# A change to a kernel

A Trainium2 kernel in raw Bass. Each change is traced through the code before it is run; then its result is given, and at the end why.

## The inputs

From the reference program:

~~~python
kernel_name = 'mk_xattn_ffn_d2_seqx_r4_843b65'
~~~

The reference program's inputs, by name, type and shape:

~~~text
x: float32 [2, 512, 256]
ctx_1024: float32 [2, 1024, 256]
fside_Bx16xSxS2_0: float32 [2, 16, 512, 1024]
fside_SxS2_0: float32 [512, 1024]
mask_1x1xSxS2_bk1: bool [1, 1, 512, 1024]
mask_BxS2_bf0: bool [2, 1024]
L0_xattn_Wq: float32 [256, 256]
L0_xattn_bq: float32 [256]
L0_xattn_Wk: float32 [256, 256]
L0_xattn_bk: float32 [256]
L0_xattn_Wv: float32 [256, 256]
L0_xattn_bv: float32 [256]
L0_xattn_Wo: float32 [256, 256]
L0_xattn_bo: float32 [256]
L0_ffn_router_w: float32 [256, 8]
L0_ffn_w0_kernel: float32 [8, 256, 1368]
L0_ffn_w1_kernel: float32 [8, 256, 1368]
L0_ffn_wo_kernel: float32 [8, 1368, 256]
L1_xattn_Wq: float32 [256, 256]
L1_xattn_bq: float32 [256]
L1_xattn_Wk: float32 [256, 256]
L1_xattn_bk: float32 [256]
L1_xattn_Wv: float32 [256, 256]
L1_xattn_bv: float32 [256]
L1_xattn_Wo: float32 [256, 256]
L1_xattn_bo: float32 [256]
L1_ffn_conf_w: float32 [8, 256]
L1_ffn_conf_b: float32 [8]
L1_ffn_gate_w: float32 [8, 1024, 256]
L1_ffn_up_w: float32 [8, 1024, 256]
L1_ffn_down_w: float32 [8, 256, 1024]
L1_ffn_wealth: float32 [8]
~~~

## The kernel

This version passes the check below. Parts that the changes do not touch are left out, as marked.

~~~python
from contextlib import ExitStack, contextmanager
import concourse.bass as bass
from concourse import mybir
F32 = mybir.dt.float32
BF16 = mybir.dt.bfloat16
U8 = mybir.dt.uint8
U32 = mybir.dt.uint32
I32 = mybir.dt.int32
ALU = mybir.AluOpType
ACT = mybir.ActivationFunctionType
AX = mybir.AxisListType
P = 128
# ... lines 13 to 16 left out
DT = D // P
# ... lines 18 to 22 left out
E1, I1 = 8, 1024
TILES = 2 * TOK // P + E1 - 1
# ... lines 25 to 276 left out
def k_stack(pr, sp, l, i, b):
    for r in range(6):
        sp.dma_start(pr.K[b][r * DH:(r + 1) * DH, bass.ds(i % 2, 1)].rearrange("d o h k -> d (o h) k"),
                     pr.t["k_scr"][l, K_PARTS[r], bass.ds(i * (HG * DH), HG * DH), b * SK:(b + 1) * SK]
                     .rearrange("(h d) k -> d h k", h=HG)).then_inc(pr.load[l][b], 16)
def q_stack(pr, sp, l, i, b):
    for r in range(6):
        sp.dma_start(pr.Q[b][r * DH:(r + 1) * DH, bass.ds(i % 2, 1)].rearrange("d o h k -> d (o h) k"),
                     pr.t["q_scr"][l, Q_PARTS[r], bass.ds(i * (HG * DH), HG * DH), b * SQ:(b + 1) * SQ]
# ... lines 286 to 403 left out
def attend(pr, l, m):
    nc, t = pr.nc, pr.t
    with pr.stage() as c:
# ... lines 407 to 441 left out
        with nc.Block() as block:
# ... lines 443 to 473 left out
            def _(pool):
                nc.gpsimd.memset(mpart[:], 1.0).then_inc(init, 1)
                def values(u, i, b):
                    pool.wait_ge(evac_done, u + 1)
                    passed(pool, pool_step)
                    nc.gpsimd.tensor_copy(V[b][:, :, :, 0:DH],
                                          m.vals[:, b * KT:(b + 1) * KT, bass.ds(i * (HG * DH), HG * DH)]
# ... lines 481 to 501 left out
                def cut_mask(kt):
                    x = cols[:, bass.ds(kt, 1)].rearrange("p o q -> p (o q)")
                    part = [cparts[:, k, bass.ds(kt, 1)].rearrange("p o q -> p (o q)") for k in range(3)]
# ... lines 505 to 522 left out
                def unit(i, b, has_next):
                    if has_next:
# ... lines 525 to 537 left out
            def _(pe):
                pe.sem_inc(pv_done, 2)
                def stack(X, rows, k, h, cols):
                    return X[0:rows, bass.ds(k, 1), h, cols].rearrange("r o c -> r (o c)")
# ... lines 542 to 553 left out
                def col_scores(u, i, b, kt, hp):
                    n = u * 16 + kt * 2 + hp
                    slot = hp
                    pe.wait_ge(exp_done, n + 1)
                    for e in range(2):
                        h = 2 * hp + e
                        mm = pe.matmul(st_ps[:, 2 * slot + e], stack(K[b], ROWS, i % 2, h, slice(kt * P, (kt + 1) * P)),
                                       stack(Q[b], ROWS, i % 2, h, slice(0, SQ)),
                                       start=True, stop=False)
                        if l == 0:
                            mm = pe.matmul(st_ps[:, 2 * slot + e], pr.ident_bf[:], m.bias_hi[:, kt], start=False, stop=True)
                        else:
                            for j in range(4):
                                mm = pe.matmul(st_ps[32 * j:32 * j + 32, 2 * slot + e], pr.ident3[:],
# ... lines 568 to 584 left out
                def unit(i, b, has_next):
                    u = i * 2 + b
                    un, nb = nxt(i, b)
                    for kt in range(KT):
                        jobs = list(a_jobs(kt)) if has_next else []
                        if kt == 0 and has_next:
# ... lines 591 to 602 left out
                        if kt == TURN_AT and has_next:
                            turn_max(un, nb, 0)
                    if has_next:
# ... lines 606 to 611 left out
            def _(act):
# ... lines 613 to 615 left out
                def max_row(u, i, b, c2):
                    act.wait_ge(mt_done, u * 2 + c2 + 1)
                    nc.scalar.activation(Q[b][STACK:ROWS, bass.ds(i % 2, 1), 2 * c2:2 * c2 + 2].rearrange("p o h q -> p (o h q)"),
# ... lines 619 to 621 left out
                def unit(i, b, has_next):
                    u = i * 2 + b
                    un, nb = nxt(i, b)
                    for kt in range(KT):
# ... lines 626 to 631 left out
                        if kt == TURN_AT and has_next:
                            max_row(un, i + b, nb, 0)
                    if has_next:
                        max_row(un, i + b, nb, 1)
                    act.wait_ge(pv_done, u * 8 + KT + 2)
                    nc.scalar.activation(m.out[:, bass.ds(i, 1), b], o_ps[:, 0], ACT.Copy).then_inc(evac_done, 1)
                units(act, unit)
            @block.vector
            def _(dve):
# ... lines 641 to 658 left out
                def unit(i, b, has_next):
                    u = i * 2 + b
                    un, nb = nxt(i, b)
                    for kt in range(KT):
                        if has_next:
# ... lines 664 to 767 left out
def moe_capacity(pr):
# ... lines 769 to 771 left out
    with pr.stage() as c:
# ... lines 773 to 862 left out
                    def link(ins):
                        count[0] += 1
                        ins.then_inc(g_step, 1)
                        dve.wait_ge(g_step, count[0])
# ... lines 867 to 926 left out
        with nc.Block() as block:
# ... lines 928 to 945 left out
            def _(pe):
                with pe.Fori(0, E0 // 2) as i:
                    for s in range(2):
                        e = i * 2 + s
                        pe.wait_ge(w_in[s], i * 64 + 64)
                        for j, (h0, hn) in enumerate(HJ):
                            if j >= 4:
                                pe.wait_ge(hid_done, e * NJ + j - 3)
                            for w, off in ((w0[s], 0), (w1[s], 256)):
                                for k in range(DT):
                                    mm = pe.matmul(h_ps[0:hn, j % 4, off:off + 256], w[:, k, h0:h0 + hn],
                                                   ein[:, k, bass.ds(e, 1)],
# ... lines 958 to 987 left out
            def _(dve):
                nc.vector.memset(eout[:, :, :, 0:1], 0.0).then_inc(e_copied, 2)
                with dve.Fori(0, E0 // 2) as i:
                    for s in range(2):
# ... lines 992 to 997 left out
                        nc.vector.tensor_copy(eout[:, bass.ds(e, 1)].rearrange("p o r m -> p (o r m)"),
# ... lines 999 to 1003 left out
def moe_top2(pr):
    nc, t = pr.nc, pr.t
    with pr.stage() as c:
        wg = pr.sb(c, "wg", [P, 2, DT, I1], F32)
# ... lines 1008 to 1012 left out
        table = pr.sb(c, "tile_table", [P, 2 * TILES + E1], I32)
        w_in = [pr.sem(f"w1_in{s}") for s in range(2)]
        def load_weights(sp, e, s):
            sp.dma_start(wg[:, s], t["gateT"][e].rearrange("(t p) i -> p t i", p=P)).then_inc(w_in[s], 16)
            sp.dma_start(wu[:, s], t["upT"][e].rearrange("(t p) i -> p t i", p=P)).then_inc(w_in[s], 16)
            sp.dma_start(wd[:, s], t["downT"][e].rearrange("(t p) d -> p t d", p=P)).then_inc(w_in[s], 16)
        with pr.stage() as c1:
            norm = NormSteps(pr, c1, "fn1")
            cw = pr.sb(c1, "conf_w", [P, DT, E1], F32)
            cb = pr.sb(c1, "conf_b", [P, E1], F32)
            wealth = pr.sb(c1, "wealth", [P, E1], F32)
            g3 = lambda name: pr.sb(c1, name, [P, NT, E1], F32)
            g2 = lambda name: pr.sb(c1, name, [P, NT], F32)
            g1 = lambda name: pr.sb(c1, name, [P, E1], F32)
# ... lines 1027 to 1031 left out
            count, tiles, end, start = g1("count"), g1("tiles"), g1("end"), g1("start")
# ... lines 1033 to 1047 left out
            with nc.Block() as block:
# ... lines 1049 to 1053 left out
                    load_weights(sp, 0, 0)
                    load_weights(sp, 1, 1)
                    sp.wait_ge(norm.s_y, NT)
                    sp.dma_start(t["y_scr"].rearrange("(t p) d -> p t d", p=P), pr.y[:]).then_inc(y_out, 16)
                    sp.wait_ge(y_out, 16)
                @block.gpsimd
                def _(pool):
                    g = nc.gpsimd
                    loose = dict(allow_small_or_imprecise_dtypes=True)
                    g.iota(steps[:], pattern=[[P, 8]], base=0, channel_multiplier=0, **loose).then_inc(iota_done, 1)
                    g.iota(line[:], pattern=[[1, P]], base=0, channel_multiplier=0, **loose).then_inc(iota_done, 1)
                    g.iota(token[:], pattern=[[P, NT]], base=0, channel_multiplier=1, **loose).then_inc(iota_done, 1)
                    norm.pool(pool)
                @block.tensor
                def _(pe):
                    norm.tensor(pe, tps)
                    pe.wait_ge(c_in, 48)
                    pe.wait_ge(norm.s_yT, NT // 2)
                    for g in range(NT):
                        for k in range(DT):
                            mm = pe.matmul(rps[:, 0, g * E1:(g + 1) * E1], pr.yT[:, k, g * P:(g + 1) * P], cw[:, k],
                                           start=(k == 0), stop=(k == DT - 1))
                    mm.then_inc(l_ready, 1)
                    pe.wait_ge(c_done, 1)
                    flat = chosen[:].rearrange("p g e -> p (g e)")
                    pe.matmul(rps[:, 1, 0:NT * E1], pr.lower[:], flat, start=True, stop=True)
                    pe.matmul(rps[:, 2, 0:NT * E1], pr.ones[:], flat, start=True, stop=True).then_inc(r_ready, 1)
                    pe.wait_ge(hot_done, 1)
                    for n in range(2 * NT):
                        mm = pe.matmul(ips[:, 0, 0:TILES], hot_row[:, n], hot_tile[:, n],
                                       start=(n == 0), stop=(n == 2 * NT - 1))
                    mm.then_inc(i_ready, 1)
                @block.scalar
                def _(act):
                    norm.scalar(act, tps)
                    act.wait_ge(z_done, 1)
                    nc.scalar.activation(bids[:], bids[:], ACT.Sigmoid).then_inc(sig_done, 1)
                    act.wait_ge(diff_done, 1)
                    nc.scalar.activation(low[:], low[:], ACT.Exp).then_inc(exp_done, 1)
                @block.vector
                def _(dve):
                    v = nc.vector
                    n_links = [0]
                    def link(ins):
                        n_links[0] += 1
                        ins.then_inc(b_step, 1)
                        dve.wait_ge(b_step, n_links[0])
                    wide = lambda a: a.unsqueeze(2).broadcast_to([P, NT, E1])
                    by_e = lambda a: a.unsqueeze(1).broadcast_to([P, NT, E1])
                    def best(src, value, one_hot):
                        link(v.tensor_reduce(value[:], src[:], AX.X, ALU.max))
                        link(v.tensor_tensor(tmp[:], src[:], wide(value[:]), ALU.is_equal))
                        link(v.tensor_tensor(tmp[:], tmp[:], by_e(pr.desc[:]), ALU.mult))
                        link(v.tensor_reduce(low[:], tmp[:], AX.X, ALU.max))
                        link(v.tensor_tensor(one_hot[:], by_e(pr.desc[:]), wide(low[:]), ALU.is_equal))
                    norm.vector(dve)
                    dve.wait_ge(l_ready, 1)
                    v.tensor_tensor(bids[:], rps[:, 0, 0:NT * E1].rearrange("p (g e) -> p g e", g=NT), by_e(cb[:]),
                                    ALU.add).then_inc(z_done, 1)
                    dve.wait_ge(sig_done, 1)
                    link(v.tensor_tensor(bids[:], bids[:], by_e(wealth[:]), ALU.mult))
                    best(bids, top[0], one[0])
                    link(v.tensor_scalar(tmp[:], one[0][:], -1.0, 1.0, ALU.mult, ALU.add))
                    link(v.tensor_tensor(rest[:], bids[:], tmp[:], ALU.mult))
                    link(v.scalar_tensor_tensor(out=rest[:], in0=one[0][:], scalar=-BIG, in1=rest[:],
                                                op0=ALU.mult, op1=ALU.add))
                    best(rest, top[1], one[1])
                    v.tensor_tensor(chosen[:], one[0][:], one[1][:], ALU.add).then_inc(c_done, 1)
                    v.tensor_tensor(low[:], top[1][:], top[0][:], ALU.subtract).then_inc(diff_done, 1)
                    dve.wait_ge(exp_done, 1)
                    link(v.tensor_scalar(slot_f[:], low[:], 1.0, None, ALU.add))
                    link(v.reciprocal(share[0][:], slot_f[:]))
                    link(v.tensor_tensor(share[1][:], low[:], share[0][:], ALU.mult))
                    dve.wait_ge(r_ready, 1)
                    link(v.memset(count[:], 0.0))
                    for g in range(NT):
                        link(v.tensor_tensor(rank[:, g], rps[:, 1, g * E1:(g + 1) * E1], count[:], ALU.add))
                        link(v.tensor_tensor(count[:], count[:], rps[:, 2, g * E1:(g + 1) * E1], ALU.add))
                    dve.wait_ge(iota_done, 3)
                    grid = big[:, 0:E1]
                    link(v.tensor_tensor(grid, count[:].unsqueeze(2).broadcast_to([P, E1, 8]),
                                         steps[:].unsqueeze(1).broadcast_to([P, E1, 8]), ALU.is_gt))
                    link(v.tensor_reduce(tiles[:], grid, AX.X, ALU.add))
                    link(v.tensor_copy(end[:, 0:1], tiles[:, 0:1]))
                    for e in range(1, E1):
                        link(v.tensor_tensor(end[:, e:e + 1], end[:, e - 1:e], tiles[:, e:e + 1], ALU.add))
                    link(v.tensor_tensor(start[:], end[:], tiles[:], ALU.subtract))
                    link(v.tensor_tensor(big[:, :, 0:7], end[:, 0:7].unsqueeze(1).broadcast_to([P, TILES, 7]),
                                         line[:, 0:TILES].unsqueeze(2).broadcast_to([P, TILES, 7]), ALU.is_le))
                    link(v.tensor_reduce(expert[:], big[:, :, 0:7], AX.X, ALU.add))
                    link(v.tensor_tensor(big[:, :, 0:4], expert[:].unsqueeze(2).broadcast_to([P, TILES, 4]),
                                         line[:, 1:8:2].unsqueeze(1).broadcast_to([P, TILES, 4]), ALU.is_equal))
                    link(v.tensor_reduce(odd[:], big[:, :, 0:4], AX.X, ALU.add))
                    link(v.tensor_copy(table[:, 0:TILES], odd[:]))
                    link(v.tensor_scalar(table[:, TILES:2 * TILES], expert[:], 1.0, None, ALU.add))
                    link(v.tensor_scalar(table[:, 2 * TILES:], end[:], 1.0, None, ALU.add))
                    for k in range(2):
                        link(v.tensor_tensor(tmp[:], one[k][:], rank[:], ALU.mult))
                        link(v.tensor_reduce(place[:], tmp[:], AX.X, ALU.add))
                        link(v.tensor_tensor(tmp[:, :, 0:7], place[:].unsqueeze(2).broadcast_to([P, NT, 7]),
                                             steps[:, 1:8].unsqueeze(1).broadcast_to([P, NT, 7]), ALU.is_ge))
                        link(v.tensor_reduce(full[:], tmp[:, :, 0:7], AX.X, ALU.add))
                        link(v.tensor_tensor(tmp[:], one[k][:], by_e(start[:]), ALU.mult))
                        link(v.tensor_reduce(tile_no[:], tmp[:], AX.X, ALU.add))
                        link(v.scalar_tensor_tensor(out=slot_f[:], in0=tile_no[:], scalar=float(P), in1=place[:],
                                                    op0=ALU.mult, op1=ALU.add))
                        link(v.tensor_copy(slots[:, k], slot_f[:]))
                        link(v.tensor_tensor(tile_no[:], tile_no[:], full[:], ALU.add))
                        link(v.scalar_tensor_tensor(out=place_k[k][:], in0=full[:], scalar=-float(P), in1=place[:],
                                                    op0=ALU.mult, op1=ALU.add))
                        link(v.tensor_tensor(hot_row[:, k * NT:(k + 1) * NT],
                                             place_k[k][:].unsqueeze(2).broadcast_to([P, NT, P]),
                                             line[:].unsqueeze(1).broadcast_to([P, NT, P]), ALU.is_equal))
                        mine = hot_tile[:, k * NT:(k + 1) * NT]
                        link(v.tensor_tensor(mine, tile_no[:].unsqueeze(2).broadcast_to([P, NT, TILES]),
                                             line[:, 0:TILES].unsqueeze(1).broadcast_to([P, NT, TILES]), ALU.is_equal))
                        ins = v.tensor_tensor(mine, mine, token[:].unsqueeze(2).broadcast_to([P, NT, TILES]), ALU.mult)
                        if k == 0:
                            link(ins)
                    ins.then_inc(hot_done, 1)
                    dve.wait_ge(i_ready, 1)
                    link(v.tensor_copy(rows[:], ips[:, 0, 0:TILES]))
        now = pr.sb(c, "rows_now", [P, 2], U32)
        xg = pr.sb(c, "xg", [P, 2, D], F32)
        xgT = pr.sb(c, "xg_T", [P, DT, P], F32)
        silu = pr.sb(c, "silu", [P, 2, 512], F32)
        prod = pr.sb(c, "silu_up", [P, 2, 512], F32)
        prodT = pr.sb(c, "silu_up_T", [P, 8, P], F32)
        y_all = pr.sb(c, "y_all", [P, TILES, D], F32)
        back = pr.sb(c, "y_back", [P, NT, 2, D], F32)
        gu_ps = pr.banks(c, "gu_ps", 4)
        tr_ps = pr.banks(c, "pt_ps", 2)
        xt_ps = pr.banks(c, "xt_ps", 1)
        y_ps = pr.banks(c, "y2_ps", 1)
        xg_in = [pr.sem(f"xg_in{s}") for s in range(2)]
        ready, pool_step, now_done, xt_ready, xT_done = (
            pr.sem(x) for x in ("weights_ready", "pool_step", "now_done", "xt_ready", "xT_done"))
        g_ready, u_ready, silu_done, prod_done, tr_ready = (
            pr.sem(x) for x in ("g_ready", "u_ready", "silu_done", "prod_done", "tr_ready"))
        pT_done = [pr.sem("pT_done0"), pr.sem("pT_done1")]
        y_ready, y_copied, y_sent, x_done = (pr.sem(x) for x in ("y2_ready", "y2_copied", "y2_sent", "x2_done"))
        back_in = [pr.sem(f"back_in{g}") for g in range(NT)]
        def tiles_of(eng, tile):
            with eng.Fori(0, TILES // 2) as i:
                for s in range(2):
                    tile(i * 2 + s, i, s, True)
            tile(TILES - 1, TILES // 2, 0, False)
        with nc.Block() as block:
            @block.sync
            def _(sp):
                def arrived(n, s):
                    sp.wait_ge(w_in[s], n * 48 + 48)
                    sp.sem_inc(ready, 1)
                arrived(0, 0)
                with sp.Fori(1, E1 // 2) as i:
                    for s in range(2):
                        last = sp.value_load(table[0:1, bass.ds(i * 2 + s - 2 + 2 * TILES, 1)], min_val=1, max_val=TILES + 1)
                        sp.wait_ge(y_ready, last)
                        load_weights(sp, i * 2 + s, s)
                        arrived(i - 1 + s, 1 - s)
                arrived(E1 // 2 - 1, 1)
            @block.gpsimd
            def _(pool):
                def fetch(T, s):
                    pool.wait_ge(xt_ready, T + 1)
                    pool.sem_inc(pool_step, 1)
                    nc.gpsimd.tensor_copy(now[:, s:s + 1], rows[:, bass.ds(T, 1)]).then_inc(now_done, 1)
                    pool.wait_ge(now_done, T + 1)
                    pool.sem_inc(pool_step, 1)
                    pool.indirect_dma_start(out=xg[:, s], out_offset=None, in_=t["y_scr"],
                                            in_offset=bass.IndirectOffsetOnAxis(ap=now[:, s:s + 1], axis=0),
                                            bounds_check=TOK - 1).then_inc(xg_in[s], 16)
                tiles_of(pool, lambda T, i, s, has_next: fetch(T, s))
                pool.wait_ge(y_sent, 16 * TILES)
                for g in range(NT):
                    for k in range(2):
                        pool.indirect_dma_start(out=back[:, g, k], out_offset=None, in_=t["row_scr"],
                                                in_offset=bass.IndirectOffsetOnAxis(ap=slots[:, k, g:g + 1], axis=0),
                                                bounds_check=TILES * P - 1).then_inc(back_in[g], 16)
            @block.tensor
            def _(pe):
                pe.sem_inc(xt_ready, 2)
                pe.sem_inc(y_ready, 1)
                def turn_x(T, i, s):
                    pe.wait_ge(xg_in[s], i * 16 + 16)
                    for k in range(DT):
                        mm = pe.transpose(xt_ps[:, 0, k * P:(k + 1) * P], xg[:, s, k * P:(k + 1) * P], pr.ident[:])
                    mm.then_inc(xt_ready, 1)
                def up(w, slot, bank, h, done):
                    for k in range(DT):
                        mm = pe.matmul(gu_ps[:, bank], xgT[:, k], w[:, bass.ds(slot, 1), k, h * 512:(h + 1) * 512],
                                       start=(k == 0), stop=(k == DT - 1))
                    mm.then_inc(done, 1)
                def turn_prod(T, h):
                    pe.wait_ge(prod_done, T * 2 + h + 3)
                    for j in range(4):
                        mm = pe.transpose(tr_ps[:, h, j * P:(j + 1) * P], prod[:, h, j * P:(j + 1) * P], pr.ident[:])
                    mm.then_inc(tr_ready, 1)
                def down(T, slot, h):
                    pe.wait_ge(pT_done[h], T + 1)
                    if h == 0:
                        pe.wait_ge(y_copied, T + 1)
                    for j in range(4 * h, 4 * h + 4):
                        mm = pe.matmul(y_ps[:, 0, 0:D], prodT[:, j], wd[:, bass.ds(slot, 1), j],
# ... lines 1258 to 1281 stand in the diff
                def tile(T, i, s, has_next):
                    for h in range(2):
                        act.wait_ge(g_ready, T * 2 + h + 1)
                        nc.scalar.activation(silu[:, h], gu_ps[:, 2 * h], ACT.Silu).then_inc(silu_done, 1)
                    act.wait_ge(tr_ready, T * 2 + 2)
                    nc.scalar.activation(prodT[:, 4:8], tr_ps[:, 1].rearrange("p (j n) -> p j n", j=4),
                                         ACT.Copy).then_inc(pT_done[1], 1)
                    act.wait_ge(y_ready, T + 2)
                    nc.scalar.activation(y_all[:, bass.ds(T, 1)], y_ps[:, 0, 0:D], ACT.Copy).then_inc(y_copied, 1)
                    act.wait_ge(y_copied, T + 2)
                    act.dma_start(t["row_scr"][bass.ds(T * P, P)], y_all[:, bass.ds(T, 1)]
                                  .rearrange("p o d -> p (o d)")).then_inc(y_sent, 16)
                act.sem_inc(y_copied, 1)
                tiles_of(act, tile)
            @block.vector
            def _(dve):
                def turn_x_out(T):
                    dve.wait_ge(xt_ready, T + 3)
                    nc.vector.tensor_copy(xgT[:], xt_ps[:, 0, 0:D].rearrange("p (k n) -> p k n", k=DT)).then_inc(xT_done, 1)
                def multiply(T, h):
                    dve.wait_ge(silu_done, T * 2 + h + 1)
                    dve.wait_ge(u_ready, T * 2 + h + 1)
                    nc.vector.tensor_tensor(prod[:, h], silu[:, h], gu_ps[:, 2 * h + 1], ALU.mult).then_inc(prod_done, 1)
                def tile(T, i, s, has_next):
                    multiply(T, 0)
                    dve.wait_ge(tr_ready, T * 2 + 1)
                    nc.vector.tensor_copy(prodT[:, 0:4], tr_ps[:, 0].rearrange("p (j n) -> p j n", j=4)).then_inc(pT_done[0], 1)
                    multiply(T, 1)
                    if has_next:
                        turn_x_out(T + 1)
                nc.vector.memset(prod[:, :, 0:1], 0.0).then_inc(prod_done, 2)
                turn_x_out(0)
                tiles_of(dve, tile)
                for g in range(NT):
                    dve.wait_ge(back_in[g], 32)
                    for k in range(2):
                        nc.vector.scalar_tensor_tensor(out=pr.x[:, g], in0=back[:, g, k], scalar=share[k][:, g:g + 1],
                                                       in1=pr.x[:, g], op0=ALU.mult, op1=ALU.add).then_inc(x_done, 1)
                        dve.wait_ge(x_done, 2 * g + k + 1)
def main_program(nc, t, stages=99):
    with ExitStack() as ctx:
        pr = Prog(nc, t)
        pr.x = pr.sb(ctx, "x_tok", [P, NT, D], F32)
        pr.y = pr.sb(ctx, "y_tok", [P, NT, D], F32)
        pr.yT = pr.sb(ctx, "y_T", [P, DT, TOK], F32)
        pr.ident = pr.sb(ctx, "ident", [P, P], F32)
        pr.ident_bf = pr.sb(ctx, "ident_bf", [P, P], BF16)
        pr.ident3 = pr.sb(ctx, "ident3", [3 * 32, 32], BF16)
        pr.K = [pr.sb(ctx, f"k_stack{b}", [P, 2, HG, SK], BF16) for b in range(B)]
        pr.Q = [pr.sb(ctx, f"q_stack{b}", [P, 2, HG, SQ], BF16) for b in range(B)]
        pr.load = [[pr.sem(f"kq_in{l}{b}") for b in range(B)] for l in range(2)]
        pr.V = [pr.sb(ctx, f"v_unit{b}", [P, KT, HG, 32], F32) for b in range(B)]
        pr.lower = pr.sb(ctx, "lower", [P, P], F32)
        pr.ones = pr.sb(ctx, "ones", [P, P], F32)
        pr.desc = pr.sb(ctx, "desc", [P, 8], F32)
        pr.place = pr.sb(ctx, "place", [P, CAP], F32)
        attention_layer(pr, 0)
        if stages >= 2:
            moe_capacity(pr)
        if stages >= 3:
            attention_layer(pr, 1)
        if stages >= 4:
            moe_top2(pr)
        x_out = pr.sem("x_out")
        with nc.Block() as block:
            @block.sync
            def _(sp):
                sp.dma_start(t["out"].rearrange("(t p) d -> p t d", p=P), pr.x[:]).then_inc(x_out, 16)
                sp.wait_ge(x_out, 16)
def laid_out(v):
    import numpy as np
    a = {k: np.asarray(x) for k, x in v.items()}
    T = lambda x: np.ascontiguousarray(np.swapaxes(x, -1, -2))
    flag = lambda x: np.ascontiguousarray(x).view(np.uint32)
    t = {
        "x": a["x"].reshape(TOK, D),
        "ctxT": T(a["ctx_1024"].reshape(B * SK, D)),
        "mask": flag(a["mask_1x1xSxS2_bk1"].reshape(SQ, SK)),
        "maskT": flag(T(a["mask_1x1xSxS2_bk1"].reshape(SQ, SK))),
        "amask": a["fside_SxS2_0"],
# ... lines 1362 to 1399 left out
~~~

## The check

Each version is built for the chip and then run in the instruction-level simulator with its race detector on. The run must end, and the outputs must be finite and agree with the reference within bounds. A version can fail by a data race, a semaphore race, a deadlock, NaN or inf, wrong values, a read of memory that it has not written, or a refusal by the build. The simulator fills memory that was never written with NaN and refuses most reads of bytes that still belong to an earlier tile.

## Change 1, to the kernel above

~~~diff
--- before.py
+++ after.py
@@ -1258,24 +1258,32 @@
                                        start=(j == 0), stop=(j == 7))
                     if h == 1:
                         mm.then_inc(y_ready, 1)
-                def tile(T, i, s, has_next):
-                    slot = pe.value_load(table[0:1, bass.ds(T, 1)], min_val=0, max_val=1)
+                slot_reg = [pe.alloc_register(f"weight_slot{s}") for s in range(2)]
+                def start(T, s):
+                    pe.reg_load(slot_reg[s], table[0:1, bass.ds(T, 1)])
                     need = pe.value_load(table[0:1, bass.ds(T + TILES, 1)], min_val=1, max_val=E1)
                     pe.wait_ge(ready, need)
                     pe.wait_ge(xT_done, T + 1)
                     pe.wait_ge(prod_done, T * 2 + 1)
-                    up(wg, slot, 0, 0, g_ready)
+                    up(wg, slot_of(s), 0, 0, g_ready)
+                def slot_of(s):
+                    return pe.snap(slot_reg[s], min_val=0, max_val=1)
+                def tile(T, i, s, has_next):
+                    slot = slot_of(s)
                     up(wu, slot, 1, 0, u_ready)
                     pe.wait_ge(prod_done, T * 2 + 2)
                     up(wg, slot, 2, 1, g_ready)
                     turn_prod(T, 0)
                     up(wu, slot, 3, 1, u_ready)
                     down(T, slot, 0)
+                    if has_next:
+                        turn_x(T + 1, i + s, 1 - s)
                     turn_prod(T, 1)
                     if has_next:
-                        turn_x(T + 1, i + s, 1 - s)
+                        start(T + 1, 1 - s)
                     down(T, slot, 1)
                 turn_x(0, 0, 0)
+                start(0, 0)
                 tiles_of(pe, tile)
             @block.scalar
             def _(act):
~~~

### Trace

1. The diff in order.
   - `slot = pe.value_load(...)` becomes two registers, `slot_reg[s]`, filled by `reg_load` in the new `start(T, s)`.
   - `start` also takes `need`, the waits on `ready`, `xT_done` and `prod_done`, and `up(wg, ..., 0, 0, g_ready)` into `gu_ps` bank 0.
   - `slot_of(s)` snaps the register.
   - `turn_x(T + 1, ...)`, which writes `xt_ps`, moves ahead of `turn_prod(T, 1)`.
   - `start(T + 1, 1 - s)` is placed before `down(T, slot, 1)`.
   - `start(0, 0)` runs before the loop.

2. Registers. T=0 loads register 0 and tile 0 snaps it. `start(1, 1)` fills register 1, so `slot` of tile 0 keeps its value for `down(0, slot, 1)`. Tile 1 uses s=1 and fills register 0 for tile 2. The last tile, TILES-1, has s=0; its predecessor has s=1 and fills register 0. `slot_of` is defined before `start` is first called. The parity holds.

3. `turn_x` moved. Does it overwrite `xt_ps` before VectorE has copied it? `start(T)` waited `xT_done >= T + 1`, which is the copy of x for T. Its input needs Pool's fetch(T+1), which waits `xt_ready >= T + 2`. With 2 initially and T+1 turns done, the value is T+3. The gather can run.

4. `xgT` rewrite. `turn_x_out(T + 1)` waits `xt_ready >= T + 4`, raised by the transposes issued after all four `up` calls of T. The Trainium skill's TensorE page says matmuls start and complete in program order, so the readers of `xgT` are done.

5. Bank 0 written early. `start(T + 1)` waits `prod_done >= 2T + 3`. The initial increment is 2, so this means multiply(T,0) has finished. It waited for `silu_done >= 2T + 1`, so ScalarE has read bank 0 too. Nothing still reads the bank.

6. The `xT_done >= T + 2` wait. VectorE reaches `turn_x_out(T + 1)` after `multiply(T, 1)`, whose `u_ready >= 2T + 2` comes from the bank 3 matmuls, already issued. No circle arises here.

7. The `ready` wait. Does it depend on the `down(T, slot, 1)` that now follows it? `y_ready` starts at 1 by `pe.sem_inc(y_ready, 1)` and gains 1 only at `if h == 1: mm.then_inc(y_ready, 1)`. When `start(T + 1)` runs, tiles 0..T-1 have finished, so `y_ready` can be at most T+1.

8. SP's sequence. `arrived(0, 0)` makes `ready` 1. Then i=1, s=0 reads `table[... 2 * TILES + 0]`, which is `end[0] + 1`, waits `y_ready` for it, loads expert 2, and only afterwards calls `arrived(0, 1)`, making `ready` 2. Next, i=1, s=1 waits `end[1] + 1` before `ready` becomes 3. At i=3, s=1 the wait is `end[5] + 1` before `ready` 7; the final `arrived` gives 8 with no further wait.

9. A first boundary with numbers. `need` is expert+1. Suppose expert 0 owns 3 tiles: `end[0]` is 3. Tile 2 is its last, T=2. `start(3, ...)` needs `ready >= 2`. SP is at `sp.wait_ge(y_ready, 4)`. `y_ready` is 1 + 2 = 3, and the fourth comes from `down(2, slot, 1)`, behind PE's wait. PE waits for SP and SP waits for PE. Before the change, tile 3 asked for `ready` after that `down`, with `y_ready` at 4.

10. Can the drawn routing avoid this? Take the last tile T of a nonempty expert e <= 5, followed by a tile of e' > e. For e' <= 6, `ready` e'+1 follows the wait on `end[e'-1] + 1`, at least T+2. For e' = 7 it follows `end[5] + 1`, again T+2 when experts between are empty. Either way `y_ready` is T+1. Tail tiles count as expert 7, since `expert` counts ends at or below T, so a boundary always exists. Only routing wholly to experts 6 and 7 would escape; each token picks two of eight by bids, so this would need every token to agree on that pair.

11. Other engines cannot break the circle: no other printed line raises `y_ready` or `ready`. ScalarE waits `y_ready >= T + 2` as well. Tiles inside one expert pass, since `need` is unchanged there; the stall comes at the first boundary.

12. Weighing. Registers, banks and `xgT` close at the lines above. The `ready`/`y_ready` circle does not depend on the schedule and is met at the first change of expert at or below 5. The forecast is a hang.

Verdict before the run: it deadlocks (chance of passing: 3 in 100).

### Result

The version deadlocked.

~~~text
DeadlockException: Deadlock detected!
simulate(): machine quiescent with 5 timeline(s) still parked — deadlock:
  Core 0: PE waits for SP, SP waits for PE.
  The program has branches, so an instruction said to be still to come may never run.
  Core 0: PE is stuck at I-9779 (RegisterAlu, just before kernel.py:1244): weights_ready (Sem108) is 1 and must be >= 2. SP I-9496 (EventSemaphore, just before kernel.py:1210) would add 1, but comes 5 instructions after I-10576, where SP is stuck; 2 more instructions would add to it.
  Core 0: SP is stuck at I-10576 (FusedRegOps, just before kernel.py:1016): y2_ready (Sem120) is 5 and must be >= 6. PE I-9822 (Matmult, kernel.py:1257) adds 1 on each pass of its loop, and PE is stuck in that loop at I-9779; 2 more instructions would add to it.
  Core 0: PL is stuck at I-9544 (EventSemaphore, just before kernel.py:1220): xt_ready (Sem111) is 8 and must be >= 9. PE I-9749 (Matmult, kernel.py:1240) adds 1 on each pass of its loop, and PE is stuck in that loop at I-9779; 1 more instruction would add to it.
  Core 0: ACT is stuck at I-10628 (FusedRegOps, just before kernel.py:1298): y2_ready (Sem120) is 5 and must be >= 6. PE I-9822 (Matmult, kernel.py:1257) adds 1 on each pass of its loop, and PE is stuck in that loop at I-9779; 2 more instructions would add to it.
  Core 0: DVE is stuck at I-10186 (EventSemaphore, just before kernel.py:1312): silu_done (Sem115) is 10 and must be >= 11. ACT I-10080 (Activation, kernel.py:1293) adds 1 on each pass of its loop, and ACT is stuck in that loop at I-10628; 5 more instructions would add to it.
~~~

## Trying a fix

Steps 7 to 9 hold: PE needs `ready` 2, SP `y_ready` 6 against 5. `arrived` must precede the wait freeing the other slot, keeping the early `start`. An empty expert would put both neighbours in one slot, so each expert also needs at least one tile.

~~~diff
--- before.py
+++ after.py
@@ -1135,4 +1135,5 @@
                                          steps[:].unsqueeze(1).broadcast_to([P, E1, 8]), ALU.is_gt))
                     link(v.tensor_reduce(tiles[:], grid, AX.X, ALU.add))
+                    link(v.tensor_scalar(tiles[:], tiles[:], 1.0, None, ALU.max))
                     link(v.tensor_copy(end[:, 0:1], tiles[:, 0:1]))
                     for e in range(1, E1):
@@ -1208,8 +1209,8 @@
                 with sp.Fori(1, E1 // 2) as i:
                     for s in range(2):
+                        arrived(i - 1 + s, 1 - s)
                         last = sp.value_load(table[0:1, bass.ds(i * 2 + s - 2 + 2 * TILES, 1)], min_val=1, max_val=TILES + 1)
                         sp.wait_ge(y_ready, last)
                         load_weights(sp, i * 2 + s, s)
-                        arrived(i - 1 + s, 1 - s)
                 arrived(E1 // 2 - 1, 1)
             @block.gpsimd
~~~

At the boundary after tile T of expert e, expert e+1 needs only `end[e - 1] + 1`, at most T+1, which `y_ready` has reached. `max` ensures that bound even for empty experts. The minimum of one tile still fits `TILES`: k nonempty experts need at most 2 * TOK / P + k - 1 tiles, the others 8 - k. The risks are an unseen consumer of `tiles` in left-out lines or a race in the early gate matmuls; both look small. Chance of passing: 88 in 100.

The patched version passed the check.

The run confirms that the patched version completes with correct outputs on the drawn inputs; it was not run on a chip. The patch cures the fault and keeps the early `start`. For e = 0 the forecast's `end[e - 1]` names no entry: `ready` 2 now waits on no `y_ready`. Given up: SP issues a load only after the other slot's weights have landed, and an empty expert takes a tile. The `ALU.max` line was not tested alone, and the run does not print whether the drawn routing leaves an expert empty. Asking a tile of each expert is more than the cure needs: only an empty expert with nonempty experts before it and tiles of another expert after it would close the circle again.

## Why change 1 failed

A wait may stand ahead of an increment only if the supplier of its count does not need that increment. Before the change, `down(T, slot, 1)` came ahead of the next tile's `pe.wait_ge(ready, need)`, so SP could pass `end[e] + 1` first and then post `ready` for the next expert.

A chip would hang too (not run): the code's waits form the circle, and the Trainium skill's hang page lists unsatisfiable semaphore waits as a cause.

The trace in hindsight. The forecast was right. Steps 7 to 9 decided it. Step 9 supposed three tiles for expert 0; the run had five, and the same arithmetic holds. Step 10's doubt about the drawn routing is settled: the stall came at the boundary out of expert 0. Step 3's count also fits: turns 0 to 5 plus the initial 2 give the reported `xt_ready` of 8.

To carry over. When a wait is moved ahead of the instruction that raises another semaphore, follow who supplies the awaited count and whether that supplier waits for the increment now behind it. Here that means each expert boundary, including experts that may have no tiles.
